# A change to a kernel

A Trainium2 kernel in Tile for eight cores. Each change is traced through the code before it is run; then its result is given, and at the end why.

## The inputs

From the reference program:

~~~python
kernel_name = 'mk_adaln_d1_jaxref_r8_d39bb7'
~~~

The reference program's inputs, by name, type and shape, before any split over the cores:

~~~text
L0_attn_x: bfloat16 [4, 1024, 128]
L0_attn_w_qkv: bfloat16 [384, 128]
L0_attn_w_proj: bfloat16 [128, 128]
L0_attn_b_proj: bfloat16 [128]
L0_ffn_g1: bfloat16 [128]
L0_ffn_g2: bfloat16 [128]
L0_ffn_wq: bfloat16 [128, 1024]
L0_ffn_wk: bfloat16 [128, 256]
L0_ffn_wv: bfloat16 [128, 256]
L0_ffn_wo: bfloat16 [1024, 128]
L0_ffn_router_w: bfloat16 [128, 8]
L0_ffn_router_b: bfloat16 [8]
L0_ffn_w1: bfloat16 [8, 128, 256]
L0_ffn_w2: bfloat16 [8, 128, 256]
L0_ffn_w3: bfloat16 [8, 256, 128]
L0_c: bfloat16 [4, 128]
L0_wmod: bfloat16 [128, 768]
~~~

## The kernel

This version passes the check below. Parts that the changes do not touch are left out, as marked.

~~~python
import numpy as np
import concourse.bass as bass
from concourse import mybir
from concourse.libnrt import (
    PhysicalAddress,
    get_dma_mask_from_physical,
    logical_to_physical_core_id,
)
DT = mybir.dt
F32, F32R, F16, BF16, U32 = DT.float32, DT.float32r, DT.float16, DT.bfloat16, DT.uint32
ACT = mybir.ActivationFunctionType
ALU = mybir.AluOpType
AX = mybir.AxisListType
ET = mybir.EngineType
CHIP = [list(range(8))]
SHIFT = 15.0
GROUPS = [[0], [1, 7], [2, 6], [3, 5], [4]]
def input_shard_spec():
    return {
        "L0_attn_x": (("core_a", "core_b"), None, None),
        "L0_c": (("core_a", "core_b"), None),
    }
def _tables():
    inv = 10000.0 ** (-np.arange(0, 64, 2, dtype=np.float32) / 64)
    d, j = np.meshgrid(np.arange(128), np.arange(4), indexing="ij")
    rope = np.zeros((2, 128, 4, 512), np.float32)
# ... lines 27 to 29 left out
        for slot in range(2):
# ... lines 31 to 39 left out
        for slot in range(2):
# ... lines 41 to 62 left out
    t32[:, 128:144] = np.tile(np.arange(8), 2)[None]
# ... lines 64 to 67 left out
def kernel(tc, ins, outs):
# ... lines 69 to 75 left out
    with ExitStack() as es:
        sb = es.enter_context(tc.tile_pool(name="sb", bufs=1))
        ps = es.enter_context(tc.tile_pool(name="ps", bufs=1, space=bass.MemoryType.PSUM))
        wk_pool = es.enter_context(tc.tile_pool(name="wk", bufs=2))
        def S(shape, dt, name, **kw):
            return sb.tile(shape, dt, name=name, **{"tag": name, **kw})
        def W(shape, dt, tag, bufs=2):
            return wk_pool.tile(shape, dt, name=tag, tag=tag, bufs=bufs)
        turn = [0]
        def P1(name, tag=None):
            if tag is None:
                turn[0] += 1
                tag = "op"[turn[0] % 2]
            return ps.tile([128, 512], F32, name=name, tag=tag, bufs=2)
        def P2(name):
            return ps.tile([128, 2, 512], F32, name=name, tag="S", bufs=2)
        V, G, A, T = nc.vector, nc.gpsimd, nc.scalar, nc.tensor
        mm = T.matmul
        PE_, AC_, DV_, PO_ = ET.PE, ET.Activation, ET.DVE, ET.Pool
        dma = nc.sync.dma_start
# ... lines 96 to 102 left out
        dma(out=cT[:], in_=ins["L0_c"][0:1, :].rearrange("o c -> c o"))
        wmod = S([128, 768], BF16, "wmod")
        dma(out=wmod[:], in_=ins["L0_wmod"][:, :])
        dma(out=t32[:], in_=t32_d[:, :])
        wqkv = S([128, 3, 128], BF16, "wqkv")
        dma(out=wqkv[:], in_=ins["L0_attn_w_qkv"][:, :].rearrange("(t h) e -> h t e", t=3))
        wp = S([128, 128], BF16, "wp")
        dma(out=wp[:], in_=ins["L0_attn_w_proj"][:, :])
        xw = x[0, :, :].rearrange("(d k j) e -> k d j e", k=2, j=4)
        xo16 = S([128, 4, 128], BF16, "xo16")
        dma(out=xo16[:], in_=xw[bass.ds(par, 1)].rearrange("o d j e -> d (o j) e"))
        rows16 = S([128, 2, 128], BF16, "rows16")
        dma(out=rows16[:, 0, :], in_=ins["L0_attn_b_proj"][:].rearrange("(o e) -> o e", o=1).to_broadcast([128, 128]))
        dma(out=rows16[:, 1, :], in_=ins["L0_ffn_g2"][:].rearrange("(o e) -> o e", o=1).to_broadcast([128, 128]))
        gc16 = S([128, 2], BF16, "gc16")
        dma(out=gc16[:, 0:1], in_=ins["L0_ffn_g1"][:].rearrange("(c o) -> c o", o=1))
        dma(out=gc16[:, 1:2], in_=ins["L0_ffn_g2"][:].rearrange("(c o) -> c o", o=1))
        wk = S([128, 256], BF16, "wk")
        dma(out=wk[:], in_=ins["L0_ffn_wk"][:, :])
        wq = S([128, 1024], BF16, "wq")
        dma(out=wq[:], in_=ins["L0_ffn_wq"][:, :])
        wv = S([128, 256], BF16, "wv")
        dma(out=wv[:], in_=ins["L0_ffn_wv"][:, :])
        rope = S([128, 4, 512], F32, "rope")
        dma(out=rope[:], in_=rope_d[:, :, :, :][bass.ds(par, 1)].rearrange("o q s u -> q (o s) u"))
        t16 = S([128, 1152], F16, "t16")
        dma(out=t16[:], in_=t16_d[:, :, :][bass.ds(pid, 1)].rearrange("o q u -> q (o u)"))
# ... lines 130 to 133 left out
        dma(out=wo[0:64, :, 0:128], in_=wov)
        dma(out=wo[64:127, :, 0:128], in_=wov[0:63])
        dma(out=wo[127:128, :, :], in_=rrow_d[:, :, :])
        rw16 = S([128, 8], BF16, "rw16")
        dma(out=rw16[:], in_=ins["L0_ffn_router_w"][:, :])
        rb16 = S([128, 8], BF16, "rb16")
        dma(out=rb16[:], in_=ins["L0_ffn_router_b"][:].rearrange("(o e) -> o e", o=1).to_broadcast([128, 8]))
        w1 = S([128, 8, 256], BF16, "w1")
        dma(out=w1[:], in_=ins["L0_ffn_w1"][:, :, :].rearrange("x c h -> c x h"))
        w2 = S([128, 8, 256], BF16, "w2")
        dma(out=w2[:], in_=ins["L0_ffn_w2"][:, :, :].rearrange("x c h -> c x h"))
        w3 = S([128, 8, 2, 128], BF16, "w3")
        dma(out=w3[:], in_=ins["L0_ffn_w3"][:, :, :].rearrange("x (b q) e -> q x b e", q=128))
        identf = t32[:, 0:128]
        iota0 = t32[:, 128:144]
        iota1 = t32[:, 144:160]
        identb = S([128, 128], BF16, "identb")
        ones16 = S([128, 128], F16, "ones16")
        onesb = S([128, 128], BF16, "onesb")
        mhalf = S([128, 8], F32, "mhalf")
        shiftb = S([128, 1], F32, "shiftb")
        id2 = S([128, 64], F16, "id2")
        wqs = S([128, 1024], BF16, "wqs")
        wks = S([128, 256], BF16, "wks")
        G.memset(mhalf[:], -0.5)
        G.memset(onesb[:], 1.0)
        G.memset(wo[0:127, :, 128:129], 0.0)
        warm = S([128, 1], F32, "warm")
        idle = S([128, 512], BF16, "idle")
        G.memset(idle[:], 0.0)
        def keep_warm(n, tag=None):
            p = P1("pidle", tag)
            for _ in range(n):
                mm(p[:], lhsT=idle[:, 0:128], rhs=idle[:], start=True, stop=True)
        V.memset(shiftb[:], -SHIFT)
        A.activation(warm[:], shiftb[:], ACT.Exp)
        V.memset(ones16[:], 1.0)
        def row(r):
            return r.rearrange("q (o e) -> q o e", o=1).to_broadcast([128, 4, 128])
        st1 = S([128, 8, 6], F32, "st1")
        mv1 = S([128, 8, 2], F32, "mv1")
        rs1 = S([128, 8], F32, "rs1")
        nb1 = S([128, 8], F32, "nb1")
        xn = S([128, 8, 128], F32, "xn")
        def ln_stats(a):
            for t in range(a, a + 4):
                V.bn_stats(st1[:, t, :], xb16[:, t, :])
                V.bn_aggr(mv1[:, t, :], st1[:, t, :])
        def ln_apply(a):
            for t in range(a, a + 4):
                if t % 4 == 3:
                    A.activation(xn[:, t, :], xb16[:, t, :], ACT.Identity, bias=nb1[:, t : t + 1], scale=rs1[:, t : t + 1])
                else:
                    V.tensor_scalar(xn[:, t, :], xb16[:, t, :], mv1[:, t, 0:1], rs1[:, t : t + 1], ALU.subtract, ALU.mult)
        cf = S([128, 1], F32, "cf")
        ce = S([128, 1], F32, "ce")
        A.activation(ce[:], cT[:], ACT.Exp, scale=-1.0)
        V.tensor_scalar(ce[:], ce[:], 1.0, None, ALU.add)
        V.reciprocal(ce[:], ce[:])
        V.tensor_tensor(cf[:], cT[:], ce[:], op=ALU.mult)
        sl = S([128, 2], BF16, "sl")
        V.tensor_copy(sl[:, 0:1], cf[:])
        V.tensor_tensor(sl[:, 1:2], cf[:], sl[:, 0:1], op=ALU.subtract)
        ln_stats(0)
        ln_stats(4)
        G.tensor_scalar(rs1[:], mv1[:, :, 1], 1e-5, None, ALU.add)
        G.tensor_tensor(rs1[:], rs1[:], mhalf[:], op=ALU.pow)
        pm = P1("pm")
        for i in range(6):
            mm(pm[:, 2 * i : 2 * i + 2], lhsT=wmod[:, 128 * i : 128 * i + 128], rhs=sl[:], start=True, stop=True)
        modT = S([128, 6], F32, "modT")
        V.tensor_reduce(modT[:], pm[:, 0:12].rearrange("c (i k) -> c i k", k=2), axis=AX.X, op=ALU.add)
        D1 = S([128, 1], F32, "D1")
        V.tensor_scalar(D1[:], modT[:, 1:2], 1.0, None, ALU.add)
        sa16 = S([128, 1], F16, "sa16")
        V.tensor_copy(sa16[:], modT[:, 0:1])
        G.tensor_copy(identb[:], identf)
# ... lines 211 to 217 left out
        pT = ps.tile([128, 2, 128], BF16, name="pT", tag="p", bufs=2)
# ... lines 219 to 222 left out
        wvT, wpT = wT[:, 0, :], wT[:, 1, :]
        pv = P1("pv")
        mm(pv[:, 0:1], lhsT=Ah[:], rhs=sa16[:], start=True, stop=True)
        mm(pv[:, 1:2], lhsT=wvT, rhs=sa16[:], start=True, stop=True)
        mm(pv[:, 128:256], lhsT=onesb[:], rhs=wpT, start=True, stop=True)
        avec = S([128, 2], F32, "avec")
        V.tensor_copy(avec[:], pv[:, 0:2])
        V.scalar_tensor_tensor(nb1[:], mv1[:, :, 0], -1.0, rs1[:], ALU.mult, ALU.mult)
        ln_apply(0)
        ln_apply(4)
        xTh = S([128, 1024], F16, "xTh")
        xTl = S([128, 1024], F16, "xTl")
        for hf in range(2):
            pt = P1("pxt")
            for t in range(4):
                T.transpose(pt[:, 128 * t : 128 * t + 128], xn[:, 4 * hf + t, :], identf)
# ... lines 239 to 282 left out
        for src, dst in ((wk, wks), (wq, wqs)):
# ... lines 284 to 292 left out
        G.tensor_tensor(g2gb[:], rows16[:, 1, :], gb, op=ALU.mult)
        G.tensor_scalar(g2gb[:], g2gb[:], float(np.sqrt(128.0)), None, ALU.mult)
        w3g = S([128, 8, 2, 128], F16, "w3g")
        G.tensor_tensor(w3g[:].rearrange("q x b e -> q (x b) e"), w3[:].rearrange("q x b e -> q (x b) e"), gb.rearrange("q (o e) -> q o e", o=1).to_broadcast([128, 16, 128]), op=ALU.mult)
        gathered = [S([128, 8, 256], BF16, f"gathered{half}") for half in range(2)]
        for g_ in gathered:
            G.memset(g_[:], 0.0)
        keep_warm(14)
        V1 = S([128, 8, 256], F32R, "V1")
        x1 = S([128, 4, 128], F32, "x1")
        eps_root = float(np.sqrt(128e-6))
        hhx = S([128, 4, 129], F32, "hhx")
        G.memset(hhx[:, :, 128:129], eps_root)
        hh = hhx[:, :, 0:128]
        tn = S([128, 4, 128], F32, "tn")
        tT = S([128, 2, 512], F16, "tT")
        tP = S([128, 2, 512], F16, "tP")
# ... lines 310 to 315 left out
        def values1(hf):
            pvv = P1("pvv", "o")
            for t in range(4):
                kb = 4 * hf + t
                for i, xt in enumerate((xTh, xTl)):
                    mm(pvv[:, 128 * t : 128 * t + 128], lhsT=xt[:, 128 * kb : 128 * kb + 128], rhs=wvT, start=(i == 0), stop=(i == 1))
            pvr = pvv[:].rearrange("q (t d) -> q t d", t=4)
            vs = V1[:, 4 * hf : 4 * hf + 4, :]
            A.copy(vs[:, :, 0:128], pvr)
            V.tensor_tensor(vs[:, :, 128:256], pvr, vs[:, :, 0:128].bitcast(F32), op=ALU.subtract)
        def scores1(j):
            qs = slice(128 * j, 128 * j + 128)
            sp = P2("s1")
            for hf in range(2):
                cs = slice(512 * hf, 512 * hf + 512)
                mm(sp[:, hf, :], lhsT=Qh[:, qs], rhs=xTh[:, cs], start=True, stop=False)
                mm(sp[:, hf, :], lhsT=Qh[:, qs], rhs=xTl[:, cs], start=False, stop=False)
                mm(sp[:, hf, :], lhsT=Ql[:, qs], rhs=xTh[:, cs], start=False, stop=True)
            V.tensor_reduce(mx[:, j : j + 1], sp[:], axis=AX.XY, op=ALU.max, negate=True)
            pe = W([128, 1024], F32, "pe1")
            A.activation(pe[:], sp[:].rearrange("q a b -> q (a b)"), ACT.Exp, bias=mx[:, j : j + 1], accum_out=rsum[:, j : j + 1])
            return pe
        def flip1(j, pe):
            PT = W([128, 8, 128], F32R, "PT1")
            for hf in range(2):
                pt = P1("ppt", "p")
                for t in range(4):
                    kb = 4 * hf + t
                    T.transpose(pt[:, 128 * t : 128 * t + 128], pe[:, 128 * kb : 128 * kb + 128], identf)
                dst = PT[:, 4 * hf : 4 * hf + 4, :]
                src = pt[:].rearrange("q (t k) -> q t k", t=4)
                if hf == 0:
                    A.copy(dst, src)
                else:
                    V.tensor_copy(dst, src)
            V.reciprocal(rsum[:, j : j + 1], rsum[:, j : j + 1])
            return PT
        def weigh1(j, PT):
            po = P1("po1", "o")
            for kb in range(8):
                mm(po[:, 0:256], lhsT=PT[:, kb, :], rhs=V1[:, kb, :], start=(kb == 0), stop=(kb == 7))
            ot = W([128, 128], F32, "ot1")
            on = W([128, 128], F32, "on1")
            A.activation(ot[:], po[:, 0:128], ACT.Copy, scale=rsum[:, j : j + 1])
            V.scalar_tensor_tensor(on[:], po[:, 128:256], rsum[:, j : j + 1], ot[:], ALU.mult, ALU.add)
            onh = W([128, 2, 128], F16, "onh1")
            A.copy(onh[:, 0, :], on[:])
            V.tensor_tensor(onh[:, 1, :], on[:], onh[:, 0, :], op=ALU.subtract)
            return onh
        def residual1(j, onh):
            p2 = P1("p2", "o")
            for i, (l, r) in enumerate(((0, 0), (0, 1), (1, 0))):
                mm(p2[:, 0:128], lhsT=onh[:, l, :], rhs=wpg[:, r, :], start=(i == 0), stop=(i == 2))
            c = slice(j, j + 1)
            V.tensor_tensor(x1[:, j, :], p2[:, 0:128], xbase[:, j, :], op=ALU.add)
            V.bn_stats(st2[:, j, :], x1[:, j, :])
            V.bn_aggr(mv2[:, j, :], st2[:, j, :])
            G.tensor_scalar(rs2[:, c], mv2[:, j, 1:2], 1e-5, None, ALU.add)
            G.tensor_tensor(rs2[:, c], rs2[:, c], mhalf[:, 0:1], op=ALU.pow)
            V.scalar_tensor_tensor(hh[:, j, :], x1[:, j, :], mv2[:, j, 0:1], cb1, ALU.subtract, ALU.mult)
        def norm2(j):
            c = slice(j, j + 1)
            V.scalar_tensor_tensor(hh[:, j, :], hh[:, j, :], rs2[:, c], sbr, ALU.mult, ALU.add)
            jk = W([128, 129], F32, "junk")
            A.activation(jk[:], hhx[:, j, :], ACT.Square, accum_out=ss2[:, c])
            G.tensor_tensor(ss2[:, c], ss2[:, c], mhalf[:, 0:1], op=ALU.pow)
        def turn2(j):
            V.tensor_scalar(tn[:, j, :], hh[:, j, :], ss2[:, j : j + 1], None, ALU.mult)
            pt = P1("ptt", "p")
            T.transpose(pt[:, 0:128], tn[:, j, :], identf)
            th = tT[:, 0, :].rearrange("c (d j) -> c j d", j=4)[:, j, :]
            tl = tT[:, 1, :].rearrange("c (d j) -> c j d", j=4)[:, j, :]
            A.activation(th, pt[:, 0:128], ACT.Copy, scale=g1c)
            V.scalar_tensor_tensor(tl, pt[:, 0:128], g1c, th, ALU.mult, ALU.subtract)
        with tc.manual_schedule(engines={PE_, AC_, DV_}):
            pes, PTs, onhs = {}, {}, {}
            for step in "S0 S1 V0 F0 V1 S2 F1 W0 S3 F2 W1 R0 F3 W2 R1 W3 N0 R2 N1 R3 I6 T0 N2 I4 T1 N3 I4 T2 I2 T3 I2".split():
                what, j = step[0], int(step[1])
                if what == "I":
                    keep_warm(j, "o")
                elif what == "S":
                    pes[j] = scores1(j)
                elif what == "V":
                    values1(j)
                elif what == "F":
                    PTs[j] = flip1(j, pes[j])
                elif what == "W":
                    onhs[j] = weigh1(j, PTs[j])
                elif what == "R":
                    residual1(j, onhs[j])
                elif what == "N":
                    norm2(j)
                else:
                    turn2(j)
        with tc.collective(replica_groups=CHIP, shared_outs=[tP[:]], sems=1, alternate_barrier_sems=True) as cc:
            for arm in tc.SwitchCoreId([ET.Pool], n=128):
                me = arm.pa.phys
                pa = PhysicalAddress.from_phys(me ^ 1)
                cc.remote_dma(tP[:], tT[:], remote_sem=cc.sems[0], pid=pa.pnc, routing_id=pa.rid, dma_engine_mask=get_dma_mask_from_physical(me, me ^ 1))
            cc.wait_inc(cc.sems[0], 16, acquire=[tP[:]])
        def rotary(p1, p2, slot, eng=None):
            c, s = rope[:, 2 * slot, :], rope[:, 2 * slot + 1, :]
            m1 = W([128, 512], F32, "m1", bufs=3)
            m2 = W([128, 512], F32, "m2")
            V.tensor_tensor(m1[:], p1[:], c, op=ALU.mult)
            V.tensor_tensor(m2[:], p2[:], s, op=ALU.mult)
            (eng or G).tensor_tensor(m1[:], m1[:], m2[:], op=ALU.add)
            return m1[:].rearrange("c (k u) -> c k u", u=64)
        def split(mv, hi, lo, eng=None):
            A.copy(hi, mv)
            (eng or G).tensor_tensor(lo, mv, hi, op=ALU.subtract)
        def proj(w, blk, t, tag):
            p = P1("pj", tag)
            for i in range(2):
                mm(p[:], lhsT=w[:, 128 * blk : 128 * blk + 128], rhs=t[:, i, :], start=(i == 0), stop=(i == 1))
            return p
        kh = S([128, 2, 8, 2, 64], F16, "kh")
        kl = S([128, 2, 8, 2, 64], F16, "kl")
        tB = S([128, 2, 8, 128], F16, "tB")
        def gather_t(slot, t, eng):
            for i in range(2):
                eng(tB[:, i, :, 64 * slot : 64 * slot + 64], t[:, i, :].rearrange("c (k u) -> c k u", u=64))
        def k_rot(m, slot, tag, eng):
            t = (tT, tP)[slot]
            return rotary(proj(wk, m, t, tag), proj(wks, m, t, tag), slot, eng)
        def k_split(mv, m, slot, eng=None):
            split(mv, kh[:, m, :, slot, :], kl[:, m, :, slot, :], eng)
        def attend_all(safe):
# ... lines 444 to 446 left out
            V.memset(va[:, :, :, 127:128].bitcast(F32), 1.0)
            def q_rot(blk, tag, eng):
                return rotary(proj(wq, blk, tT, tag), proj(wqs, blk, tT, tag), 0, eng)
            def q_split(mv, blk):
                split(mv, *(t[:, blk, :].rearrange("c (k u) -> c k u", u=64) for t in (qh, ql)))
            def values(kp, tag):
                p = P1("pvp", tag)
                for kk in range(2):
                    kb = 2 * kp + kk
                    for i in range(2):
                        mm(p[:, 256 * kk : 256 * kk + 256], lhsT=tB[:, i, kb, :], rhs=wv[:], start=(i == 0), stop=(i == 1))
                pr = p[:].rearrange("q (k h v) -> q k h v", k=2, h=4)
                dst = va[:, 2 * kp : 2 * kp + 2, :, :]
                A.copy(dst[:, :, :, 0:64], pr)
                V.tensor_tensor(dst[:, :, :, 64:127], pr[:, :, :, 0:63], dst[:, :, :, 0:63].bitcast(F32), op=ALU.subtract)
# ... lines 462 to 467 left out
            def row_max(blk):
                m = blk % 2
                D = S([128, 512], BF16, "Dmax")
# ... lines 471 to 487 left out
            def scores(blk, gi, D):
                m = blk % 2
                sp = P2("s2")
                parts, off = [], 0
                for kb in GROUPS[gi]:
                    parts.append((kb, off, 512 - 64 * kb))
                    off += 512 - 64 * kb
                for kb, o, n in parts:
                    qsl = slice(64 * kb, 512)
                    for ti, (kk, qq) in enumerate(terms):
                        for h, r in enumerate(halves):
                            mm(sp[:, h, o : o + n], lhsT=kk[r, m, kb, :, :].rearrange("c s u -> c (s u)"), rhs=qq[r, blk, qsl], start=(ti == 0), stop=False, skip_group_check=True)
                    if D is not None:
                        for h, r in enumerate(halves):
                            mm(sp[:, h, o : o + n], lhsT=ones16[r, :], rhs=D[r, qsl], start=False, stop=False, skip_group_check=True)
                    for h, r in enumerate(halves):
                        mm(sp[:, h, o : o + 64], lhsT=maskt[r, :], rhs=id2[r, :], start=False, stop=True, skip_group_check=True)
                pe = W([128, 2, 512], F32R, "pe2", bufs=3)
                if D is None:
                    A.activation(pe[:, :, 0:off], sp[:, :, 0:off], ACT.Exp, scale=0.125, bias=shiftb[:])
                else:
                    A.activation(pe[:, :, 0:off], sp[:, :, 0:off], ACT.Exp, scale=0.125)
                return parts, pe
            def weigh(blk, gi, parts, pe, oo):
                m = blk % 2
                for kb, o, n in parts:
                    for h in range(2):
                        mm(oo[h][:, 64 * kb : 512], lhsT=va[:, kb, 2 * m + h, :], rhs=pe[:, h, o : o + n], start=(kb == 0), stop=(gi == 4), skip_group_check=True)
            def evac(oo, last):
                res = [(W([128, 4, 128], BF16, "oh"), W([128, 4, 128], BF16, "ol")) for h in range(2)]
                srcs = [o[:].rearrange("c (d j) -> c j d", j=4) for o in oo]
                if last:
                    for h in range(2):
                        A.copy(res[h][0][:], srcs[h])
                    for h in range(2):
                        V.tensor_tensor(res[h][1][:], srcs[h], res[h][0][:], op=ALU.subtract)
                    return res
                fs = [W([128, 4, 128], F32, "of") for h in range(2)]
                V.tensor_copy(fs[0][:], srcs[0])
                A.copy(fs[1][:], srcs[1])
                for h in range(2):
                    V.tensor_copy(res[h][0][:], fs[h][:])
                    G.tensor_tensor(res[h][1][:], fs[h][:], res[h][0][:], op=ALU.subtract)
                return res
            def project(blk, h, pair, tag="p"):
                head = 2 * blk + h
                for jp in range(2):
                    py = P1("py", tag)
                    pyv = py[:, 0:258].rearrange("q (j e) -> q j e", j=2)
                    for jj in range(2):
                        for i, o_ in enumerate(pair):
                            mm(pyv[:, jj, :], lhsT=o_[:, 2 * jp + jj, :], rhs=wo[:, head, :], start=(i == 0), stop=(i == 1))
                    ri = rinv[:, head, 2 * jp : 2 * jp + 2]
                    V.reciprocal(ri, pyv[:, :, 128])
                    for jj in range(2):
                        j = 2 * jp + jj
                        base = hh if head == 0 else acc
                        V.scalar_tensor_tensor(acc[:, j, :], pyv[:, jj, 0:128], rinv[:, head, j : j + 1], base[:, j, :], ALU.mult, ALU.add)
# ... lines 546 to 548 left out
            with tc.manual_schedule(engines={PE_, AC_, DV_, PO_}):
                if not safe:
# ... lines 551 to 556 left out
                    k_split(k1, 0, 1, V)
                    gather_t(1, tP, V.tensor_copy)
                else:
                    q_split(q_rot(0, "p", V), 0)
                    Ds[0] = row_max(0)
                nxt = scores(0, 0, Ds.get(0))
                values(0, "p")
                values(3, "p")
                done, qv, kv = None, None, None
                for i, (n, blk, gi) in enumerate(items):
                    cur = nxt
                    if i + 1 < len(items):
                        n2, b2, g2 = items[i + 1]
                        if safe and g2 == 0:
                            Ds[b2] = row_max(b2)
                        nxt = scores(b2, g2, Ds.get(b2))
                    if gi == 0:
                        oo = (P1("oA", "o"), P1("oB", "o"))
                    if n == 0 and gi < 2:
                        values(1 + gi, "p")
                    weigh(blk, gi, *cur, oo)
                    if gi == 0:
                        if kv is not None:
                            k_split(*kv)
                            kv = None
                        if n < 7:
                            qv = q_rot(order[n + 1], "p", G)
                    if gi in (1, 2) and n > 0:
                        project(order[n - 1], gi - 1, done[gi - 1])
                    if gi == 2 and n < 7:
                        q_split(qv, order[n + 1])
                    if gi == 3 and n in (1, 2) and not safe:
                        kv = (k_rot(1, n - 1, "p", G), 1, n - 1)
                    if gi == 4:
                        done = evac(oo, n == 7)
                for h in range(2):
                    project(7, h, done[h], "po"[h])
            return accx, rinv
        ov = out[:, :, :].rearrange("b (d k h j) e -> h k d b (j e)", k=2, h=2, j=2)
        def moe(accx, rinv):
            acc = accx[:, :, 0:128]
            four = [128, 4, 2, 8]
            def over8(a):
                return a.rearrange("q j (k o) -> q j k o", o=1).to_broadcast(four)
            def over4(a):
                return a.rearrange("q (o k x) -> q o k x", o=1, k=2).to_broadcast(four)
            def flat(a):
                return a[:].rearrange("q j k x -> q j (k x)")
            yT = S([128, 512], F32, "yT")
            yT16 = S([128, 512], F16, "yT16")
            msq = S([128, 4], F32, "msq")
            rstd = S([128, 4], F32, "rstd")
            lg = S([128, 4, 8], F32, "lg")
            mx8 = S([128, 4, 8], F32, "mx8")
# ... lines 611 to 619 left out
            sc = S([128, 4, 2], F32, "sc")
            base = S([128, 4, 128], F32, "base")
            ag = S([128, 4, 128], F32, "ag")
            cum = S([128, 4, 16], F32, "cum")
            val = S([128, 4, 16], F32, "val")
            best = S([128, 4, 1], F32, "best")
            ohr = S([128, 4, 8], F16, "ohr")
            kept = S([128, 4, 16], F32, "kept")
            wy = S([128, 4], F32, "wy")
            wx = S([128, 4], F32, "wx")
            mk = S([128, 8, 512], F16, "mk", tag="b2")
            xm = S([128, 8, 512], F16, "xm", tag="b3")
            gm = S([128, 2, 8, 512], F16, "gm", tag="b1")
            fo = [S([128, 2, 128], BF16, f"fo{half}") for half in range(2)]
            G.memset(cnt[:], 0.0)
            with tc.manual_schedule(engines={PE_, AC_, DV_, PO_}):
# ... lines 636 to 646 left out
                V.scalar_tensor_tensor(okr[:], rflat, 1e28, okr[:], ALU.is_le, ALU.mult)
                V.tensor_reduce(oks[:], okr[:], axis=AX.X, op=ALU.add)
                V.tensor_scalar(cnt[:, 16:17], oks[:], 63.5, None, ALU.is_lt)
                pl = P1("pl", "o")
                for j in range(4):
                    mm(pl[:, 8 * j : 8 * j + 8], lhsT=yT[:, 128 * j : 128 * j + 128], rhs=rwf[:], start=True, stop=True)
                keep_warm(12)
                V.tensor_tensor(lg[:], pl[:, 0:32].rearrange("q (j x) -> q j x", j=4), r4.to_broadcast([128, 4, 8]), op=ALU.mult)
                V.tensor_tensor(lg[:], lg[:], rbf[:].rearrange("q (o x) -> q o x", o=1).to_broadcast([128, 4, 8]), op=ALU.add)
                for j in range(4):
                    V.max(mx8[:, j, :], lg[:, j, :])
                for j in range(4):
                    V.max_index(ix8[:, j, :], mx8[:, j, :], lg[:, j, :])
                V.tensor_tensor(oh[:], over4(iota0), over8(ix8[:, :, 0:2]), op=ALU.is_equal)
                with nc.allow_low_precision(reason="counts of at most four are exact"):
                    V.tensor_reduce(cnt[:, 0:16], oh[:].rearrange("q j k x -> q (k x) j"), axis=AX.X, op=ALU.add)
                V.tensor_tensor(sc[:, :, 0], mx8[:, :, 1], mx8[:, :, 0], op=ALU.subtract)
                A.activation(sc[:, :, 1], sc[:, :, 0], ACT.Exp)
                A.activation(warm[:], sc[:, 0, 0:1], ACT.Gelu)
                A.copy(yT16[:], yT[:])
                V.tensor_tensor(ohv[:], oh[:], over4(iota1), op=ALU.mult)
                V.tensor_copy(ohc[:, 0], oh[:, 0])
                V.tensor_scalar(sc[:, :, 0], sc[:, :, 1], 1.0, None, ALU.add)
                V.tensor_tensor(ohc[:, 1], ohc[:, 0], oh[:, 1], op=ALU.add)
                V.reciprocal(sc[:, :, 0], sc[:, :, 0])
                V.tensor_tensor(ohc[:, 2], ohc[:, 1], oh[:, 2], op=ALU.add)
                V.tensor_tensor(sc[:, :, 1], sc[:, :, 1], sc[:, :, 0], op=ALU.mult)
                V.tensor_tensor(ohc[:, 3], ohc[:, 2], oh[:, 3], op=ALU.add)
                V.tensor_tensor(ohs[:], oh[:], over8(sc[:]), op=ALU.mult)
                V.tensor_tensor(ohc[:, :, 1, :], ohc[:, :, 1, :], ohc[:, :, 0, :], op=ALU.add)
# ... lines 677 to 680 left out
            G.tensor_tensor(base[:], base[:], x1[:], op=ALU.add)
            G.tensor_tensor(ag[:], acc, row(g2gb[:]), op=ALU.mult)
            with tc.manual_schedule(engines={PE_, AC_, DV_}):
                pc = P1("pc", "p")
                for r in range(8):
                    cr = count[:, 128 * r : 128 * r + 128]
                    mm(pc[:, 0:16], lhsT=cr, rhs=call[:, r, 0:16], start=(r == 0), stop=False, skip_group_check=True)
                    mm(pc[:, 8:16], lhsT=cr, rhs=call[:, r, 0:8], start=False, stop=(r == 7), skip_group_check=True)
                keep_warm(6)
                mm(pc[:, 16:24], lhsT=onesb[:], rhs=call[:, :, 16], start=True, stop=True, skip_group_check=True)
                V.tensor_tensor(cum[:], flat(ohc), pc[:, 0:16].rearrange("q (o x) -> q o x", o=1).to_broadcast([128, 4, 16]), op=ALU.add)
                V.scalar_tensor_tensor(val[:], cum[:], 512.0, flat(ohv), ALU.is_lt, ALU.mult)
                V.tensor_reduce(best[:], val[:], axis=AX.X, op=ALU.max)
                for j in range(4):
                    V.tensor_scalar(ohr[:, j, :], iota1[:, 0:8], best[:, j, :], rstd[:, j : j + 1], ALU.is_equal, ALU.mult)
                badf = S([128, 1], F32, "badf")
                badi = S([128, 1], DT.int32, "badi")
                pab = [P2("pab") for _ in range(2)]
                def spread(e):
                    p = P1("pmk")
                    for j in range(4):
                        mm(p[:, 128 * j : 128 * j + 128], lhsT=ohr[:, j, e : e + 1].to_broadcast([128, 128]), rhs=identb[:], start=True, stop=True)
                    A.copy(mk[:, e, :], p[:])
                    V.tensor_tensor(xm[:, e, :], mk[:, e, :], yT16[:], op=ALU.mult)
                def hidden(hb, e):
                    for k, w in enumerate((w1, w2)):
                        mm(pab[hb][:, k, :], lhsT=w[:, e, 128 * hb : 128 * hb + 128], rhs=xm[:, e, :], start=(e == 0), stop=(e == 7))
                def gelu(hb, half):
                    cs = slice(256 * half, 256 * half + 256)
                    a1 = W([128, 256], F32, "a1", bufs=4)
                    gel = W([128, 256], F16, "gel", bufs=4)
                    A.copy(a1[:], pab[hb][:, 0, cs])
                    V.tensor_tensor(a1[:], a1[:], pab[hb][:, 1, cs], op=ALU.mult)
                    A.activation(gel[:], a1[:], ACT.Gelu)
                    return gel
                def select(hb, half, gel):
                    cs = slice(256 * half, 256 * half + 256)
                    for e in range(0, 8, 4):
                        V.tensor_tensor(gm[:, hb, e : e + 4, cs], mk[:, e : e + 4, cs], gel[:].rearrange("q (o t) -> q o t", o=1).to_broadcast([128, 4, 256]), op=ALU.mult)
                def output(hb, j):
                    for e in range(8):
                        mm(py[j][:, 0:128], lhsT=gm[:, hb, e, 128 * j : 128 * j + 128], rhs=w3g[:, e, hb, :], start=(hb == 0 and e == 0), stop=(hb == 1 and e == 7))
                spread(0)
                spread(1)
                for e in range(8):
                    if e + 2 < 8:
                        spread(e + 2)
                    hidden(0, e)
                V.scalar_tensor_tensor(kept[:], cum[:], 512.0, flat(ohs), ALU.is_lt, ALU.mult)
                V.tensor_reduce(badf[:], pc[:, 16:24], axis=AX.X, op=ALU.add)
                V.tensor_reduce(wy[:], kept[:], axis=AX.X, op=ALU.add)
                V.tensor_copy(badi[:], badf[:])
                for e in range(8):
                    hidden(1, e)
                gels = [gelu(0, half) for half in range(2)]
                V.tensor_scalar(wx[:], wy[:], -1.0, 1.0, ALU.mult, ALU.add)
                V.tensor_tensor(wy[:], wy[:], rstd[:], op=ALU.mult)
                for half in range(2):
                    select(0, half, gels[half])
                V.tensor_tensor(wx[:], wx[:], rstd[:], op=ALU.mult)
                V.tensor_tensor(wy[:], wy[:], msq[:], op=ALU.mult)
                for j in range(4):
                    V.scalar_tensor_tensor(base[:, j, :], ag[:, j, :], wx[:, j : j + 1], base[:, j, :], ALU.mult, ALU.add)
                py = [P1("py3") for _ in range(4)]
                for j in range(4):
                    output(0, j)
                gels = [gelu(1, half) for half in range(2)]
                for half in range(2):
                    select(1, half, gels[half])
                    for j in (2 * half, 2 * half + 1):
                        output(1, j)
                for half in range(2):
                    for jj in range(2):
                        j = 2 * half + jj
                        V.scalar_tensor_tensor(fo[half][:, jj, :], py[j][:, 0:128], wy[:, j : j + 1], base[:, j, :], ALU.mult, ALU.add)
            with tc.collective(replica_groups=CHIP, shared_outs=[g_[:] for g_ in gathered], sems=2, alternate_barrier_sems=True) as cc:
                for arm in tc.SwitchCoreId([ET.Pool], n=256):
                    lg_ = arm.logical
# ... lines 759 to 766 left out
                    if r == 0:
                        for half in range(2):
                            cc.wait_inc(cc.sems[half], 64, acquire=[gathered[half][:]])
            for half in range(2):
                for k in range(2):
# ... lines 772 to 778 left out
~~~

## The check

Each version is built for the chip and then run in the instruction-level simulator with its race detector on. The run must end, and the outputs must be finite and agree with the reference within bounds. A version can fail by a data race, a semaphore race, a deadlock, NaN or inf, wrong values, a read of memory that it has not written, or a refusal by the build. The simulator fills memory that was never written with NaN and refuses most reads of bytes that still belong to an earlier tile. Tile gives a tile its slot at its first write; tiles of one tag take their slots in the order in which the code first writes them, while other ready work may be reordered; a deadlock over slots is found when the kernel is built.

## Change 1, to the kernel above

~~~diff
--- before.py
+++ after.py
@@ -151,14 +151,18 @@
         ones16 = S([128, 128], F16, "ones16")
         onesb = S([128, 128], BF16, "onesb")
         mhalf = S([128, 8], F32, "mhalf")
+        warm = S([128, 1], F32, "warm")
+        warmp = S([128, 1], F32, "warmp")
+        onep = S([128, 1], F32, "onep")
+        V.memset(onep[:], 1.0)
         shiftb = S([128, 1], F32, "shiftb")
         id2 = S([128, 64], F16, "id2")
         wqs = S([128, 1024], BF16, "wqs")
         wks = S([128, 256], BF16, "wks")
         G.memset(mhalf[:], -0.5)
+        G.tensor_tensor(warmp[:], onep[:], mhalf[:, 0:1], op=ALU.pow)
         G.memset(onesb[:], 1.0)
         G.memset(wo[0:127, :, 128:129], 0.0)
-        warm = S([128, 1], F32, "warm")
         idle = S([128, 512], BF16, "idle")
         G.memset(idle[:], 0.0)
         def keep_warm(n, tag=None):
@@ -179,7 +183,10 @@
             for t in range(a, a + 4):
                 V.bn_stats(st1[:, t, :], xb16[:, t, :])
                 V.bn_aggr(mv1[:, t, :], st1[:, t, :])
+            G.tensor_scalar(rs1[:, a : a + 4], mv1[:, a : a + 4, 1], 1e-5, None, ALU.add)
+            G.tensor_tensor(rs1[:, a : a + 4], rs1[:, a : a + 4], mhalf[:, 0:4], op=ALU.pow)
         def ln_apply(a):
+            V.scalar_tensor_tensor(nb1[:, a : a + 4], mv1[:, a : a + 4, 0], -1.0, rs1[:, a : a + 4], ALU.mult, ALU.mult)
             for t in range(a, a + 4):
                 if t % 4 == 3:
                     A.activation(xn[:, t, :], xb16[:, t, :], ACT.Identity, bias=nb1[:, t : t + 1], scale=rs1[:, t : t + 1])
@@ -196,8 +203,6 @@
         V.tensor_tensor(sl[:, 1:2], cf[:], sl[:, 0:1], op=ALU.subtract)
         ln_stats(0)
         ln_stats(4)
-        G.tensor_scalar(rs1[:], mv1[:, :, 1], 1e-5, None, ALU.add)
-        G.tensor_tensor(rs1[:], rs1[:], mhalf[:], op=ALU.pow)
         pm = P1("pm")
         for i in range(6):
             mm(pm[:, 2 * i : 2 * i + 2], lhsT=wmod[:, 128 * i : 128 * i + 128], rhs=sl[:], start=True, stop=True)
@@ -227,7 +232,6 @@
         mm(pv[:, 128:256], lhsT=onesb[:], rhs=wpT, start=True, stop=True)
         avec = S([128, 2], F32, "avec")
         V.tensor_copy(avec[:], pv[:, 0:2])
-        V.scalar_tensor_tensor(nb1[:], mv1[:, :, 0], -1.0, rs1[:], ALU.mult, ALU.mult)
         ln_apply(0)
         ln_apply(4)
         xTh = S([128, 1024], F16, "xTh")
@@ -295,8 +299,6 @@
         w3g = S([128, 8, 2, 128], F16, "w3g")
         G.tensor_tensor(w3g[:].rearrange("q x b e -> q (x b) e"), w3[:].rearrange("q x b e -> q (x b) e"), gb.rearrange("q (o e) -> q o e", o=1).to_broadcast([128, 16, 128]), op=ALU.mult)
         gathered = [S([128, 8, 256], BF16, f"gathered{half}") for half in range(2)]
-        for g_ in gathered:
-            G.memset(g_[:], 0.0)
         keep_warm(14)
         V1 = S([128, 8, 256], F32R, "V1")
         x1 = S([128, 4, 128], F32, "x1")
@@ -332,11 +334,11 @@
                 mm(sp[:, hf, :], lhsT=Qh[:, qs], rhs=xTl[:, cs], start=False, stop=False)
                 mm(sp[:, hf, :], lhsT=Ql[:, qs], rhs=xTh[:, cs], start=False, stop=True)
             V.tensor_reduce(mx[:, j : j + 1], sp[:], axis=AX.XY, op=ALU.max, negate=True)
-            pe = W([128, 1024], F32, "pe1")
+            pe = W([128, 1024], F32, "big", bufs=4)
             A.activation(pe[:], sp[:].rearrange("q a b -> q (a b)"), ACT.Exp, bias=mx[:, j : j + 1], accum_out=rsum[:, j : j + 1])
             return pe
         def flip1(j, pe):
-            PT = W([128, 8, 128], F32R, "PT1")
+            PT = W([128, 8, 128], F32R, "big", bufs=4)
             for hf in range(2):
                 pt = P1("ppt", "p")
                 for t in range(4):
@@ -384,12 +386,14 @@
             pt = P1("ptt", "p")
             T.transpose(pt[:, 0:128], tn[:, j, :], identf)
             th = tT[:, 0, :].rearrange("c (d j) -> c j d", j=4)[:, j, :]
-            tl = tT[:, 1, :].rearrange("c (d j) -> c j d", j=4)[:, j, :]
             A.activation(th, pt[:, 0:128], ACT.Copy, scale=g1c)
+            return pt
+        def low2(j, pt):
+            th, tl = (tT[:, i, :].rearrange("c (d j) -> c j d", j=4)[:, j, :] for i in range(2))
             V.scalar_tensor_tensor(tl, pt[:, 0:128], g1c, th, ALU.mult, ALU.subtract)
         with tc.manual_schedule(engines={PE_, AC_, DV_}):
-            pes, PTs, onhs = {}, {}, {}
-            for step in "S0 S1 V0 F0 V1 S2 F1 W0 S3 F2 W1 R0 F3 W2 R1 W3 N0 R2 N1 R3 I6 T0 N2 I4 T1 N3 I4 T2 I2 T3 I2".split():
+            pes, PTs, onhs, pts = {}, {}, {}, {}
+            for step in "S0 S1 V0 F0 V1 S2 F1 W0 S3 F2 W1 R0 F3 W2 R1 W3 N0 R2 N1 R3 I2 T0 L0 T1 N2 L1 I3 N3 T2 L2 I3 T3 L3".split():
                 what, j = step[0], int(step[1])
                 if what == "I":
                     keep_warm(j, "o")
@@ -405,8 +409,10 @@
                     residual1(j, onhs[j])
                 elif what == "N":
                     norm2(j)
+                elif what == "T":
+                    pts[j] = turn2(j)
                 else:
-                    turn2(j)
+                    low2(j, pts[j])
         with tc.collective(replica_groups=CHIP, shared_outs=[tP[:]], sems=1, alternate_barrier_sems=True) as cc:
             for arm in tc.SwitchCoreId([ET.Pool], n=128):
                 me = arm.pa.phys
@@ -421,6 +427,22 @@
             V.tensor_tensor(m2[:], p2[:], s, op=ALU.mult)
             (eng or G).tensor_tensor(m1[:], m1[:], m2[:], op=ALU.add)
             return m1[:].rearrange("c (k u) -> c k u", u=64)
+        def raw_begin(w, blk, t, tag):
+            p = proj(w, blk, t, tag)
+            raw = W([128, 512], F32, "raw")
+            swp = W([128, 512], F32, "swp")
+            A.copy(raw[:], p[:])
+            for h in range(2):
+                for k in range(2):
+                    a, b = 64 * h + 32 * k, 64 * h + 32 * (1 - k)
+                    dma(out=swp[a : a + 32, :], in_=raw[b : b + 32, :])
+            return raw, swp
+        def raw_cos(rs, slot):
+            V.tensor_tensor(rs[0][:], rs[0][:], rope[:, 2 * slot, :], op=ALU.mult)
+        def raw_sin(rs, slot):
+            V.tensor_tensor(rs[1][:], rs[1][:], rope[:, 2 * slot + 1, :], op=ALU.mult)
+            G.tensor_tensor(rs[0][:], rs[0][:], rs[1][:], op=ALU.add)
+            return rs[0][:].rearrange("c (k u) -> c k u", u=64)
         def split(mv, hi, lo, eng=None):
             A.copy(hi, mv)
             (eng or G).tensor_tensor(lo, mv, hi, op=ALU.subtract)
@@ -502,7 +524,7 @@
                             mm(sp[:, h, o : o + n], lhsT=ones16[r, :], rhs=D[r, qsl], start=False, stop=False, skip_group_check=True)
                     for h, r in enumerate(halves):
                         mm(sp[:, h, o : o + 64], lhsT=maskt[r, :], rhs=id2[r, :], start=False, stop=True, skip_group_check=True)
-                pe = W([128, 2, 512], F32R, "pe2", bufs=3)
+                pe = W([128, 2, 512], F32R, "big", bufs=4)
                 if D is None:
                     A.activation(pe[:, :, 0:off], sp[:, :, 0:off], ACT.Exp, scale=0.125, bias=shiftb[:])
                 else:
@@ -562,7 +584,17 @@
                 nxt = scores(0, 0, Ds.get(0))
                 values(0, "p")
                 values(3, "p")
-                done, qv, kv = None, None, None
+                todo = {n: [(wq, order[n + 2], tT, 0, (qh, ql))] for n in range(6)}
+                if not safe:
+                    for n, slot in ((1, 0), (2, 1)):
+                        todo[n].append((wk, 1, (tT, tP)[slot], slot, None))
+                done, q1, work, ready = None, None, [], []
+                def finish(item, mv):
+                    w, blk_, t, slot, dst = item
+                    if dst is None:
+                        k_split(mv, blk_, slot)
+                    else:
+                        q_split(mv, blk_)
                 for i, (n, blk, gi) in enumerate(items):
                     cur = nxt
                     if i + 1 < len(items):
@@ -572,23 +604,34 @@
                         nxt = scores(b2, g2, Ds.get(b2))
                     if gi == 0:
                         oo = (P1("oA", "o"), P1("oB", "o"))
-                    if n == 0 and gi < 2:
-                        values(1 + gi, "p")
+                        if n == 0:
+                            values(1, "p")
+                            q1 = q_rot(order[1], "p", G)
+                        else:
+                            jobs = todo.get(n, [])
+                            work = [(it, raw_begin(it[0], it[1], it[2], "p")) for it in jobs]
+                    if n == 0 and gi == 1:
+                        values(2, "p")
+                        work = [(it, raw_begin(it[0], it[1], it[2], "p")) for it in todo[0]]
                     weigh(blk, gi, *cur, oo)
-                    if gi == 0:
-                        if kv is not None:
-                            k_split(*kv)
-                            kv = None
-                        if n < 7:
-                            qv = q_rot(order[n + 1], "p", G)
                     if gi in (1, 2) and n > 0:
                         project(order[n - 1], gi - 1, done[gi - 1])
-                    if gi == 2 and n < 7:
-                        q_split(qv, order[n + 1])
-                    if gi == 3 and n in (1, 2) and not safe:
-                        kv = (k_rot(1, n - 1, "p", G), 1, n - 1)
+                    if gi == 1:
+                        for it, mv in ready:
+                            finish(it, mv)
+                        ready = []
+                    if gi == 2:
+                        if n == 0:
+                            q_split(q1, order[1])
+                        for it, rs in work:
+                            raw_cos(rs, it[3])
                     if gi == 4:
                         done = evac(oo, n == 7)
+                        ready = [(it, raw_sin(rs, it[3])) for it, rs in work]
+                        work = []
+                    if n == 7 and gi == 0 and not safe:
+                        for g_ in gathered:
+                            G.memset(g_[:], 0.0)
                 for h in range(2):
                     project(7, h, done[h], "po"[h])
             return accx, rinv
@@ -602,6 +645,11 @@
                 return a.rearrange("q (o k x) -> q o k x", o=1, k=2).to_broadcast(four)
             def flat(a):
                 return a[:].rearrange("q j k x -> q j (k x)")
+            def over_channels(col):
+                p = P1("pover", "p")
+                for j in range(4):
+                    mm(p[:, 128 * j : 128 * j + 128], lhsT=col(j).to_broadcast([128, 128]), rhs=identb[:], start=True, stop=True)
+                return p
             yT = S([128, 512], F32, "yT")
             yT16 = S([128, 512], F16, "yT16")
             msq = S([128, 4], F32, "msq")
@@ -622,8 +670,10 @@
             ag = S([128, 4, 128], F32, "ag")
             cum = S([128, 4, 16], F32, "cum")
             val = S([128, 4, 16], F32, "val")
-            best = S([128, 4, 1], F32, "best")
-            ohr = S([128, 4, 8], F16, "ohr")
+            best = S([128, 4, 1], F16, "best")
+            rst16 = S([128, 4], F16, "rst16")
+            yR = S([128, 512], F16, "yR")
+            B = S([128, 512], F16, "B")
             kept = S([128, 4, 16], F32, "kept")
             wy = S([128, 4], F32, "wy")
             wx = S([128, 4], F32, "wx")
@@ -650,7 +700,7 @@
                 pl = P1("pl", "o")
                 for j in range(4):
                     mm(pl[:, 8 * j : 8 * j + 8], lhsT=yT[:, 128 * j : 128 * j + 128], rhs=rwf[:], start=True, stop=True)
-                keep_warm(12)
+                keep_warm(3, "o")
                 V.tensor_tensor(lg[:], pl[:, 0:32].rearrange("q (j x) -> q j x", j=4), r4.to_broadcast([128, 4, 8]), op=ALU.mult)
                 V.tensor_tensor(lg[:], lg[:], rbf[:].rearrange("q (o x) -> q o x", o=1).to_broadcast([128, 4, 8]), op=ALU.add)
                 for j in range(4):
@@ -663,7 +713,11 @@
                 V.tensor_tensor(sc[:, :, 0], mx8[:, :, 1], mx8[:, :, 0], op=ALU.subtract)
                 A.activation(sc[:, :, 1], sc[:, :, 0], ACT.Exp)
                 A.activation(warm[:], sc[:, 0, 0:1], ACT.Gelu)
+                A.copy(rst16[:], rstd[:])
+                pR = over_channels(lambda j: rst16[:, j : j + 1])
                 A.copy(yT16[:], yT[:])
+                V.tensor_tensor(yR[:], yT16[:], pR[:], op=ALU.mult)
+                keep_warm(8, "o")
                 V.tensor_tensor(ohv[:], oh[:], over4(iota1), op=ALU.mult)
                 V.tensor_copy(ohc[:, 0], oh[:, 0])
                 V.tensor_scalar(sc[:, :, 0], sc[:, :, 1], 1.0, None, ALU.add)
@@ -686,69 +740,76 @@
                     cr = count[:, 128 * r : 128 * r + 128]
                     mm(pc[:, 0:16], lhsT=cr, rhs=call[:, r, 0:16], start=(r == 0), stop=False, skip_group_check=True)
                     mm(pc[:, 8:16], lhsT=cr, rhs=call[:, r, 0:8], start=False, stop=(r == 7), skip_group_check=True)
-                keep_warm(6)
                 mm(pc[:, 16:24], lhsT=onesb[:], rhs=call[:, :, 16], start=True, stop=True, skip_group_check=True)
+                keep_warm(5, "o")
                 V.tensor_tensor(cum[:], flat(ohc), pc[:, 0:16].rearrange("q (o x) -> q o x", o=1).to_broadcast([128, 4, 16]), op=ALU.add)
                 V.scalar_tensor_tensor(val[:], cum[:], 512.0, flat(ohv), ALU.is_lt, ALU.mult)
-                V.tensor_reduce(best[:], val[:], axis=AX.X, op=ALU.max)
-                for j in range(4):
-                    V.tensor_scalar(ohr[:, j, :], iota1[:, 0:8], best[:, j, :], rstd[:, j : j + 1], ALU.is_equal, ALU.mult)
+                with nc.allow_low_precision(reason="expert numbers are exact"):
+                    V.tensor_reduce(best[:], val[:], axis=AX.X, op=ALU.max)
+                pB = over_channels(lambda j: best[:, j, :])
+                A.copy(B[:], pB[:])
                 badf = S([128, 1], F32, "badf")
                 badi = S([128, 1], DT.int32, "badi")
                 pab = [P2("pab") for _ in range(2)]
                 def spread(e):
-                    p = P1("pmk")
-                    for j in range(4):
-                        mm(p[:, 128 * j : 128 * j + 128], lhsT=ohr[:, j, e : e + 1].to_broadcast([128, 128]), rhs=identb[:], start=True, stop=True)
-                    A.copy(mk[:, e, :], p[:])
-                    V.tensor_tensor(xm[:, e, :], mk[:, e, :], yT16[:], op=ALU.mult)
-                def hidden(hb, e):
+                    V.tensor_scalar(mk[:, e, :], B[:], float(e + 1), None, ALU.is_equal)
+                    V.tensor_tensor(xm[:, e, :], mk[:, e, :], yR[:], op=ALU.mult)
+                def hidden(hb, e, cs):
                     for k, w in enumerate((w1, w2)):
-                        mm(pab[hb][:, k, :], lhsT=w[:, e, 128 * hb : 128 * hb + 128], rhs=xm[:, e, :], start=(e == 0), stop=(e == 7))
-                def gelu(hb, half):
+                        mm(pab[hb][:, k, cs], lhsT=w[:, e, 128 * hb : 128 * hb + 128], rhs=xm[:, e, cs], start=(e == 0), stop=(e == 7), skip_group_check=True)
+                def gelu_in(hb, half):
                     cs = slice(256 * half, 256 * half + 256)
                     a1 = W([128, 256], F32, "a1", bufs=4)
-                    gel = W([128, 256], F16, "gel", bufs=4)
                     A.copy(a1[:], pab[hb][:, 0, cs])
                     V.tensor_tensor(a1[:], a1[:], pab[hb][:, 1, cs], op=ALU.mult)
+                    return a1
+                def gelu_out(a1):
+                    gel = W([128, 256], F16, "gel", bufs=4)
                     A.activation(gel[:], a1[:], ACT.Gelu)
                     return gel
                 def select(hb, half, gel):
                     cs = slice(256 * half, 256 * half + 256)
                     for e in range(0, 8, 4):
                         V.tensor_tensor(gm[:, hb, e : e + 4, cs], mk[:, e : e + 4, cs], gel[:].rearrange("q (o t) -> q o t", o=1).to_broadcast([128, 4, 256]), op=ALU.mult)
-                def output(hb, j):
-                    for e in range(8):
+                def output(hb, j, es):
+                    for e in es:
                         mm(py[j][:, 0:128], lhsT=gm[:, hb, e, 128 * j : 128 * j + 128], rhs=w3g[:, e, hb, :], start=(hb == 0 and e == 0), stop=(hb == 1 and e == 7))
-                spread(0)
-                spread(1)
+                lo4, hi4 = range(4), range(4, 8)
                 for e in range(8):
-                    if e + 2 < 8:
-                        spread(e + 2)
-                    hidden(0, e)
+                    spread(e)
+                    hidden(0, e, slice(0, 512))
                 V.scalar_tensor_tensor(kept[:], cum[:], 512.0, flat(ohs), ALU.is_lt, ALU.mult)
                 V.tensor_reduce(badf[:], pc[:, 16:24], axis=AX.X, op=ALU.add)
                 V.tensor_reduce(wy[:], kept[:], axis=AX.X, op=ALU.add)
                 V.tensor_copy(badi[:], badf[:])
+                a1s = [gelu_in(0, half) for half in range(2)]
+                V.tensor_scalar(wx[:], wy[:], -1.0, 1.0, ALU.mult, ALU.add)
                 for e in range(8):
-                    hidden(1, e)
-                gels = [gelu(0, half) for half in range(2)]
-                V.tensor_scalar(wx[:], wy[:], -1.0, 1.0, ALU.mult, ALU.add)
-                V.tensor_tensor(wy[:], wy[:], rstd[:], op=ALU.mult)
-                for half in range(2):
-                    select(0, half, gels[half])
+                    hidden(1, e, slice(0, 256))
+                for e in range(8):
+                    hidden(1, e, slice(256, 512))
+                gels = [gelu_out(a1) for a1 in a1s]
                 V.tensor_tensor(wx[:], wx[:], rstd[:], op=ALU.mult)
-                V.tensor_tensor(wy[:], wy[:], msq[:], op=ALU.mult)
-                for j in range(4):
-                    V.scalar_tensor_tensor(base[:, j, :], ag[:, j, :], wx[:, j : j + 1], base[:, j, :], ALU.mult, ALU.add)
+                select(0, 0, gels[0])
+                select(0, 1, gels[1])
                 py = [P1("py3") for _ in range(4)]
                 for j in range(4):
-                    output(0, j)
-                gels = [gelu(1, half) for half in range(2)]
-                for half in range(2):
-                    select(1, half, gels[half])
-                    for j in (2 * half, 2 * half + 1):
-                        output(1, j)
+                    output(0, j, range(8))
+                for j in range(2):
+                    V.scalar_tensor_tensor(base[:, j, :], ag[:, j, :], wx[:, j : j + 1], base[:, j, :], ALU.mult, ALU.add)
+                g10 = gelu_out(gelu_in(1, 0))
+                select(1, 0, g10)
+                for es in (lo4, hi4):
+                    for j in (0, 1):
+                        output(1, j, es)
+                a11 = gelu_in(1, 1)
+                g11 = gelu_out(a11)
+                for j in range(2, 4):
+                    V.scalar_tensor_tensor(base[:, j, :], ag[:, j, :], wx[:, j : j + 1], base[:, j, :], ALU.mult, ALU.add)
+                select(1, 1, g11)
+                for es in (lo4, hi4):
+                    for j in (2, 3):
+                        output(1, j, es)
                 for half in range(2):
                     for jj in range(2):
                         j = 2 * half + jj
~~~

### Trace

**Step 1. Hunks in order.**
- Setup: `warm` moves up; `warmp` and `onep` are new [128,1] tiles, with one Pool `pow`.
- Layer norm 1: `rs1` and `nb1` are formed per half of four columns.
- `gathered` memsets leave the setup.
- `pe1`, `PT1` and `pe2` (2, 2 and 3 slots of 4 KiB) share the tag "big", 4 slots.
- `turn2` splits into `turn2` and `low2`; the step string changes.
- New `raw_begin`, `raw_cos`, `raw_sin`; tags "raw" and "swp", each [128,512] F32 with the default `bufs=2`.
- Attention loop: `todo`, `work`, `ready`, `finish`; `raw_begin` at `gi == 0`, finish at the next `gi == 1`; the `gathered` memset at `n == 7`.
- Experts: `over_channels`, `rst16`, `yR`, `B`; `best` becomes F16; `hidden` takes a column slice; gelu splits; two `wy` products go.

**Step 2. Setup and layer norm.** Does each new read have a writer? `V.memset(onep[:], 1.0)` and `G.memset(mhalf[:], -0.5)` both precede the `pow` on `warmp`. `ln_stats(0)` writes `mv1` columns 0..3, then forms `rs1[:, 0:4]`; `ln_stats(4)` does 4..7. `ln_apply(a)` forms `nb1[:, a:a+4]` before the Identity activation reads it. All operands are SBUF tiles, so Pool touches no PSUM. Sound.

**Step 3. Tag "big" in the first attention.** Is there a slot cycle with four slots? First writes: S0 pe0, S1 pe1, F0 PT0, S2 pe2 fill four. F1 writes PT1 and needs pe0's slot; pe0 was last read by F0, earlier. S3 needs pe1 (read by F1) or PT0 (read by W0), both earlier. F2 needs one more, freed by W0. F3 needs one, freed by F2 or W1. Every freeing step stands before its waiter in the string. In the second attention only `nxt` and `cur` live at once, which leaves spare slots. Space falls from 28 KiB to 16 KiB, while "raw" and "swp" add 8 KiB, so the setup does not grow by this exchange.

**Step 4. `turn2` and `low2`.** `pts[j]` holds a "p" slot from T to L. The string has T0 L0, T1 N2 L1, T2 L2, T3 L3, so at most one is open; the warm-up uses "o". `th` is written in T and read in L. Nothing is held across a second request.

**Step 5. `raw_begin` data flow.** Writers: `A.copy(raw[:], p[:])` fills all 128 rows; four DMAs fill `swp` rows 0..31, 32..63, 64..95, 96..127. `raw_cos` then overwrites `raw` in place while the DMAs may still read it. Tile records the write-after-read and makes Vector wait for the completion semaphore. Whether swapping rows gives exactly what `wqs` gave, sign included, depends on the omitted fill of `wks` and `wqs` and on `_tables`; that stays open and carries no weight.

**Step 6. Slots of "raw" and "swp" by hand.** How many are live at once? The block runs under `tc.manual_schedule(engines={PE_, AC_, DV_, PO_})`, so Activation's order is the written one. `items` is not printed, but the loop's tests treat it as n = 0..7, each with gi = 0..4. Take `safe` false.
- n=0, gi=1: `todo[0]` has one job. `raw_begin` writes r0 (slot 0) and s0.
- n=0, gi=2: `raw_cos` updates r0.
- n=0, gi=4: `ready = [(it, raw_sin(rs, it[3])) ...]`. The returned view is `rs[0]`, that is r0 itself. s0 is dead after the Pool add; r0 is not.
- n=1, gi=0: `todo[1]` holds the wq job, and `todo[n].append((wk, 1, (tT, tP)[slot], slot, None))` adds a second. The list comprehension calls `raw_begin` twice. r1 takes slot 1. r2 needs slot 0, which r0 still holds.
- n=1, gi=1: only here does `for it, mv in ready: finish(it, mv)` run `q_split`, whose `A.copy(hi, mv)` and Pool `tensor_tensor(lo, mv, hi)` are the last readers of r0.

So `A.copy(raw[:], p[:])` for r2 waits for r0's release, and that release needs an `A.copy` placed later in the same Activation order. Between them on Activation also stands the Exp of `scores` for the next item. The wait closes on itself.

**Step 7. Can anything break that cycle?** Is r0 finished earlier? `ready` is filled only at gi == 4 and emptied only at gi == 1, so n=0's entry cannot go before n=1, gi=1. Does the tag get more slots? `W([128, 512], F32, "raw")` passes no `bufs`, so `bufs=2` applies, while `m1` was given 3. Could Activation be reordered? `AC_` is among the manual engines, so the later copy is not moved ahead. At n=2 the same recurs with two old and two new tiles: four wanted, two available. With `safe` true each n has at most one job, so at most two are live and that branch is free of it; but `if not safe` shows the other branch is built, and the memset of `gathered` sits only there.

**Step 8. Remaining attention places.** `gathered` is cleared at n=7, before the later collective, under `not safe`; it is ordered by Tile's tracking. `finish` passes no engine, so Pool forms the low part from SBUF. `q1` uses the older rotary and is split at gi=2 of n=0.

**Step 9. Expert part.** Is the scale kept? Formerly `mk` carried `rstd` and `gm` inherited it, with `wy` multiplied by `rstd` and `msq`; if msq·rstd² is 1, the product cancels. Now `mk` is 0 or 1, `yR` carries `rstd`, and `wy` stays plain, which agrees. `spread` tests `B == e + 1`; formerly `iota1[:, 0:8]` against `best`, so the base of one rests on an omitted table. `hidden(1, e, slice(0, 256))` completes before the second half's `start=True`; the Trainium skill's page on PSUM says `first_mm` clears bits of the whole bank, not data, and the finished half accumulates no more. Values survive. F16 `best` sits inside `allow_low_precision`.

**Step 10. Weighing.** The slot cycle of "raw" is met on every schedule that keeps Activation's written order, and it is found when the kernel is built, before any value can differ. The row-swap sign in step 5 is only possible and comes later. The forecast is a deadlock: r2's first write waits on readers of r0 that stand behind it.

Verdict before the run: it deadlocks (chance of passing: 4 in 100).

### Result

The version deadlocked.

~~~text
concourse.bass_interp.DeadlockException: Deadlock detected!
Tile raw_1012 (needed by I-1014, InstTensorCopy from kernel.py::434) is waiting for a slot of tag 'raw' (without tag= or offset=, a tile's tag is its name) of pool 'wk' (bufs=2); all of that tag's slots are held by raw_1002, raw_899.
If the tiles on a line above must be live at the same time, raise bufs= for their tag or give some of them another tag.
Core 0, ins I-1015, InstDMACopy from kernel.py::438 deadlocked waiting for instruction I-1014, InstTensorCopy from kernel.py::434 to complete in instruction I-1015
Core 0, ins I-1016, InstDMACopy from kernel.py::438 deadlocked waiting for instruction I-1014, InstTensorCopy from kernel.py::434 to complete in instruction I-1016
Core 0, ins I-1039, InstActivation from kernel.py::529 deadlocked waiting for instruction I-1014, InstTensorCopy from kernel.py::434 to start in instruction I-1039
Core 0, ins I-1060, InstTensorCopy from kernel.py::447 deadlocked waiting for instruction I-1039, InstActivation from kernel.py::529 to start in instruction I-1060
Core 0, ins I-1061, InstTensorTensor from kernel.py::448 deadlocked waiting for instruction I-1060, InstTensorCopy from kernel.py::447 to complete in instruction I-1061
Core 0, ins I-1080, InstActivation from kernel.py::529 deadlocked waiting for instruction I-1060, InstTensorCopy from kernel.py::447 to start in instruction I-1080
Core 0, ins I-1080, InstActivation from kernel.py::529 deadlocked waiting for instruction I-1039, InstActivation from kernel.py::529 to start in instruction I-1080
Core 0, ins I-1081, InstMatmult from kernel.py::537 deadlocked waitin
~~~

## Trying a fix

Step 6 found it: raw_1012 is its r2, raw_899 r0, raw_1002 r1; I-1060 and I-1061 are r0's split, behind I-1014. A repair must finish the old tiles before `raw_begin`; moving `finish` also covers n=2 and costs no space, unlike four slots.

~~~diff
--- before.py
+++ after.py
@@ -609,4 +609,7 @@
                             q1 = q_rot(order[1], "p", G)
                         else:
+                            for it, mv in ready:
+                                finish(it, mv)
+                            ready = []
                             jobs = todo.get(n, [])
                             work = [(it, raw_begin(it[0], it[1], it[2], "p")) for it in jobs]
@@ -617,8 +620,4 @@
                     if gi in (1, 2) and n > 0:
                         project(order[n - 1], gi - 1, done[gi - 1])
-                    if gi == 1:
-                        for it, mv in ready:
-                            finish(it, mv)
-                        ready = []
                     if gi == 2:
                         if n == 0:
~~~

At every n from 1 on, the previous raw tiles get their last readers before new ones are requested, so two slots suffice, even for the two jobs at n=1 and n=2. The "swp" tiles already end at gi=4. No buffer is added. The early finish waits only for work written at gi=4. What remains is what the deadlock hid: the sign of the row swap against the left-out rope table, and the expert numbering from `iota1`. Chance of passing: 80 in 100.

The patched version passed the check.

The run confirms that splitting the old `raw` tiles before `raw_begin` ends the deadlock and that the row swap and expert numbering agree with the reference; the patched version was not run on a chip. The patch cures the fault, but shortens the distance between `raw_sin` and `finish`. "A repair must finish the old tiles before `raw_begin`" is too strong: four slots would also do. "The early finish waits only for work written at gi=4" is false: its `A.copy` also stands behind the Exp of the `scores` at `gi == 0`.

## Why change 1 failed

The rule comes from the message: a tag's slots must cover all tiles that are live together. A tile is live until its last use, which for r0 is its last reader. Before the change, the `m1` view of `qv` ended at `gi == 2`, that of `kv` began at `gi == 3`, and `k_split(*kv)` stood before the next `q_rot`, so one carried view was live at a time, with `bufs=3`.

On a chip. The build stops while the instructions are being ordered, so no program exists and nothing reaches a chip.

The trace in hindsight. The forecast was right, and steps 6 and 7 decided it.

Step 1 is loose: "`raw_begin` at `gi == 0`" holds only from `n == 1` on; at `n == 0` the call is at `gi == 1`, as step 6 has it. Its "next `gi == 1`" is, from `n == 1` on, that of the next block, since `ready` is filled only at `gi == 4`. The counts in steps 3, 6 and 7 recount correctly.

Steps 5 and 9 rested on omitted lines (`wks`, `wqs`, the tables, the relation of `msq` and `rstd`). The patched version keeps all of those lines and agrees with the reference, so those doubts are settled for the checked inputs. Step 6 also assumed the unprinted `items`.

To carry over. When a change carries a tile, or a view of it, from one loop trip into a later one, count for each trip the tiles of its tag live together, those carried in and those newly made, and compare the largest count with `bufs`. Where the engine's order is manual, check that the last reader of the old tile is written before the first write of the tile that needs its slot.
